# A change to a kernel

A Trainium2 kernel in Tile. Each change is traced through the code before it is run; then its result is given, and at the end why.

## The inputs

From the reference program:

~~~python
kernel_name = 'mk_gnn_resnorm_d1_gnn_r16_9d0d69'
_drawn_inputs = setup_inputs
def setup_inputs(seed: int=0):
    np.random.seed(seed)
    _w = jnp.asarray
    def _rec_inputs():
        import jax
        import jax.numpy as jnp
        _gk = jax.random.key(seed)
        x = -0.0003713 + 1 * jax.random.normal(jax.random.fold_in(_gk, 1), (6250, 256), jnp.float32)
        src = jax.random.randint(jax.random.fold_in(_gk, 2), (100000,), 0, 6250, jnp.int32)
        dst = jax.random.randint(jax.random.fold_in(_gk, 3), (100000,), 0, 6250, jnp.int32)
        _o = jnp.argsort(dst, stable=True)
        src = src[_o]
        dst = dst[_o]
        return (x, src, dst)
    x, src, dst = _rec_inputs()
    def _L0_gnn_setup():
        import jax, jax.numpy as jnp
        import numpy as np
        N_NODES = 3125
        def _gcn_layer(h_in, W, b, src, dst, norm_edge, n_nodes):
            h = h_in @ W
            msg = h[src] * norm_edge[:, None]
            agg = jax.ops.segment_sum(msg, dst, num_segments=n_nodes)
            return agg + b
        key = jax.random.key(seed)
        ks = jax.random.split(key, 8)
        n, c_in, c_out = (N_NODES, 256, 256)
        hid = 2 * c_out
        E = 50000
        x = jax.random.normal(ks[0], (n, c_in), dtype=jnp.float32)
        edge_index = jax.random.randint(ks[1], (2, E), 0, n, dtype=jnp.int64)
        def glorot(k, fan_in, fan_out):
            s = jnp.sqrt(6.0 / (fan_in + fan_out)).astype(jnp.float32)
            return jax.random.uniform(k, (fan_in, fan_out), jnp.float32, -s, s)
        return {'x': x, 'edge_index': edge_index, 'W1': glorot(ks[2], c_in, hid), 'b1': jnp.zeros((hid,), jnp.float32), 'W2': glorot(ks[3], hid, hid), 'b2': jnp.zeros((hid,), jnp.float32), 'W3': glorot(ks[4], hid, c_out), 'b3': jnp.zeros((c_out,), jnp.float32)}
    _L0_gnn_all = _L0_gnn_setup()
    _L0_gnn_in = {k: v for k, v in _L0_gnn_all.items() if k in ('W1', 'b1', 'W2', 'b2', 'W3', 'b3')}
    del _L0_gnn_all
    return {'x': x, 'src': src, 'dst': dst, 'L0_gnn_W1': _L0_gnn_in['W1'], 'L0_gnn_b1': _L0_gnn_in['b1'], 'L0_gnn_W2': _L0_gnn_in['W2'], 'L0_gnn_b2': _L0_gnn_in['b2'], 'L0_gnn_W3': _L0_gnn_in['W3'], 'L0_gnn_b3': _L0_gnn_in['b3']}
def setup_inputs(seed=0):
    import zlib
    import numpy as np
    out = dict(_drawn_inputs(seed))
    spreads = {'L0_gnn_b1': (0.0, 0.267), 'L0_gnn_b2': (0.0, 0.1), 'L0_gnn_b3': (0.0, 0.1)}
    factors = {'L0_gnn_W1': 8.0}
    for name, (base, spread) in spreads.items():
        noise = np.random.default_rng([zlib.crc32(name.encode()), seed]).standard_normal(out[name].shape)
        drawn = base * np.exp(spread * noise) if base else spread * noise
        out[name] = jnp.asarray(drawn.astype(out[name].dtype))
    for name, factor in factors.items():
        out[name] = (out[name] * factor).astype(out[name].dtype)
    return out
~~~

## The kernel

This version passes the check below. Parts that the changes do not touch are left out, as marked.

~~~python
from contextlib import ExitStack
import concourse.bass as bass
import concourse.tile as tile
from concourse import mybir
from concourse.bass import ds
from concourse.masks import make_identity
from concourse._compat import with_exitstack
F32 = mybir.dt.float32
F32R = mybir.dt.float32r
BF16 = mybir.dt.bfloat16
I32 = mybir.dt.int32
U8 = mybir.dt.uint8
AF = mybir.ActivationFunctionType
ALU = mybir.AluOpType
DVE = mybir.EngineType.DVE
SP = mybir.EngineType.SP
POOL = mybir.EngineType.Pool
ACT = mybir.EngineType.Activation
P = 128
EPS = 1e-5
Q = 125
KF = 16
CAP = KF * P
GRP = 10
SOON = 2
LATE = 6
HOTS = 4
MORE = 12
PIECE = 5
SPLIT = ((1, 2, 4), (1, 2, 4), (3, 4, 6))
FEW = 20
TEAM = 3
TEAMS = 2
PACE = 2
HOME = 19
MANY = 29
ALONE = 2
G = 5
GB = Q // G
WIDE = 5
EVEN = Q // 16 * 16
def by_rows(queue, tile_rows, dram_rows, store=False):
    for s in (slice(0, EVEN), slice(EVEN, Q)):
        if store:
            queue.dma_start(out=dram_rows[s], in_=tile_rows[s])
        else:
            queue.dma_start(out=tile_rows[s], in_=dram_rows[s])
@with_exitstack
def general_path(ctx: ExitStack, tc: tile.TileContext, x, flat, wts, load_w3, room, out):
    nc = tc.nc
    w1_sb, w2_sb, w3_sb, b1, b2_sb, b3 = wts
    N, C = x.shape
    HID = w1_sb.shape[2]
    EC = flat.shape[1]
    E = flat.shape[0] * EC
    NB = (N + P - 1) // P
    NPAD = NB * P
    NBIN = NB + 1
    LAST = N - (NB - 1) * P
    NCH = (E + NB * (P - 1)) // P
    NST = NCH + 2
    KC = C // P
    KH = HID // P
    const = ctx.enter_context(tc.tile_pool(name="const", bufs=1))
    dram = ctx.enter_context(tc.tile_pool(name="dram", bufs=1, space=bass.MemoryType.DRAM))
    table0 = dram.tile([NPAD, C], F32, name="table0")
    table1 = dram.tile([NPAD, HID], F32, name="table1")
    table2 = dram.tile([NPAD, C], F32, name="table2")
    binned = dram.tile([P * NST, 1], I32, name="binned")
    b1_sb = const.tile([P, HID], F32, name="b1_sb")
    nc.scalar.dma_start(out=b1_sb, in_=bass.AP(tensor=b1.tensor, offset=b1.offset, ap=[[0, P], [1, HID]]))
    b3_sb = const.tile([P, C], F32, name="b3_sb")
    nc.scalar.dma_start(out=b3_sb, in_=bass.AP(tensor=b3.tensor, offset=b3.offset, ap=[[0, P], [1, C]]))
    agg = const.tile([P, NB, HID], F32, name="agg")
    dinv = const.tile([P, NB], F32, name="dinv")
    ident = const.tile([P, P], F32, name="ident")
    make_identity(nc, ident)
    cols_i = const.tile([P, P], I32, name="cols_i")
    nc.gpsimd.iota(cols_i, pattern=[[1, P]], base=0, channel_multiplier=0)
    cols = const.tile([P, P], F32, name="cols")
    nc.vector.tensor_copy(cols, cols_i)
    ones = const.tile([P, P], F32, name="ones")
    nc.vector.memset(ones, 1.0)
    sidx = const.tile([P, NST], I32, name="sidx")
    dlo = const.tile([P, NST], F32, name="dlo")
    blk_of = const.tile([1, NST], I32, name="blk_of")
    with tc.tile_pool(name="edges", bufs=1) as ep, \
            tc.tile_pool(name="scan", bufs=1) as sp, \
            tc.tile_pool(name="xin", bufs=4) as xp, \
            tc.tile_pool(name="ps_small", bufs=1, space=bass.MemoryType.PSUM) as pss:
        both = room[:, :2 * EC].bitcast(I32).rearrange("p (c t) -> p c t", t=2)
        nc.sync.dma_start(out=both, in_=flat)
        src_i = ep.tile([P, EC], I32, name="src_i", tag="e1")
        nc.vector.tensor_copy(src_i, both[:, :, 0])
        dst_i = ep.tile([P, EC], I32, name="dst_i", tag="e0")
        nc.vector.tensor_copy(dst_i, both[:, :, 1])
        pad = ep.tile([P, NST], I32, name="pad", tag="g0")
        nc.gpsimd.memset(pad, N * 256 + P)
        nc.sync.dma_start(out=binned.rearrange("(p g) o -> p (g o)", p=P), in_=pad)
        upper = ep.tile([P, P], F32, name="upper")
        part_i = ep.tile([P, 1], I32, name="part_i")
        nc.gpsimd.iota(part_i, pattern=[[0, 1]], base=0, channel_multiplier=1)
        part = ep.tile([P, 1], F32, name="part")
        nc.vector.tensor_copy(part, part_i)
        nc.vector.tensor_scalar(upper, cols, part, None, op0=ALU.is_gt)
        upper_eq = ep.tile([P, P], F32, name="upper_eq")
        nc.vector.tensor_scalar(upper_eq, cols, part, None, op0=ALU.is_ge)
        blk_i = ep.tile([P, EC], I32, name="blk_i", tag="e2")
# ... lines 109 to 115 left out
        cnt = ep.tile([P, NBIN], F32, name="cnt")
        for b in range(NBIN):
            eq = sp.tile([P, EC], BF16, name="eq")
            nc.vector.tensor_scalar(eq, blk, float(b), None, op0=ALU.is_equal, op1=ALU.add,
                                    accum_out=cnt[:, b:b + 1])
        tot_ps = pss.tile([P, NBIN], F32, name="tot_ps")
        nc.tensor.matmul(tot_ps, lhsT=ones, rhs=cnt, start=True, stop=True)
        tot_i = ep.tile([P, NBIN], I32, name="tot_i")
        nc.vector.tensor_scalar(tot_i, tot_ps, float(P - 1), None, op0=ALU.add)
        nch_i = ep.tile([P, NBIN], I32, name="nch_i")
        nc.vector.tensor_single_scalar(nch_i, tot_i, 7, op=ALU.logical_shift_right)
        nch = ep.tile([P, NBIN], F32, name="nch")
        nc.vector.tensor_copy(nch, nch_i)
        end = ep.tile([P, NBIN], F32, name="end")
        nc.vector.tensor_tensor_scan(end, ones[:, :NBIN], nch, 0.0, op0=ALU.mult, op1=ALU.add)
        first = ep.tile([P, NBIN], F32, name="first")
        nc.vector.tensor_sub(first, end, nch)
        before_ps = pss.tile([P, NBIN], F32, name="before_ps")
        nc.tensor.matmul(before_ps, lhsT=upper, rhs=cnt, start=True, stop=True)
        base = ep.tile([P, NBIN], F32, name="base")
        nc.vector.tensor_scalar(base, first, float(P), -1.0, op0=ALU.mult, op1=ALU.add)
        off = ep.tile([P, NBIN], F32, name="off")
# ... lines 138 to 140 left out
        for b in range(NBIN):
            mask = sp.tile([P, EC], I32, name="mask")
            nc.vector.tensor_scalar(mask, blk, float(b), None, op0=ALU.is_equal)
            rank = sp.tile([P, EC], F32, name="rank")
            nc.vector.tensor_tensor_scan(rank, ones[:, 0:1].to_broadcast([P, EC]), mask, off[:, b:b + 1], op0=ALU.mult, op1=ALU.add)
            nc.vector.copy_predicated(pos, mask, rank)
        pos_i = ep.tile([P, EC], I32, name="pos_i", tag="e0")
        nc.vector.tensor_copy(pos_i, pos)
        chunk_i = ep.tile([P, EC], I32, name="chunk_i", tag="e1")
        nc.vector.tensor_single_scalar(chunk_i, pos_i, 7, op=ALU.logical_shift_right)
        row_i = ep.tile([P, EC], I32, name="row_i", tag="e2")
# ... lines 152 to 160 left out
        totc_ps = pss.tile([NB, 1], F32, name="totc_ps")
        nc.tensor.matmul(totc_ps, lhsT=cnt[:, :NB], rhs=ones[:, 0:1], start=True, stop=True)
        totc_i = ep.tile([NB, 1], I32, name="totc_i")
        nc.vector.tensor_scalar(totc_i, totc_ps, float(P - 1), None, op0=ALU.add)
        nchc_i = ep.tile([NB, 1], I32, name="nchc_i")
        nc.vector.tensor_single_scalar(nchc_i, totc_i, 7, op=ALU.logical_shift_right)
        nchc = ep.tile([NB, 1], F32, name="nchc")
        nc.vector.tensor_copy(nchc, nchc_i)
        endc_ps = pss.tile([NB, 1], F32, name="endc_ps")
        nc.tensor.matmul(endc_ps, lhsT=upper_eq[:NB, :NB], rhs=nchc, start=True, stop=True)
        endc = ep.tile([NB, 1], F32, name="endc")
        nc.vector.tensor_copy(endc, endc_ps)
        chunk_no = ep.tile([NB, NST], I32, name="chunk_no", tag="g1")
        nc.gpsimd.iota(chunk_no, pattern=[[1, NST]], base=0, channel_multiplier=0)
        ended = ep.tile([NB, NST], F32, name="ended")
        nc.vector.tensor_scalar(ended, chunk_no, endc, None, op0=ALU.is_ge)
        for c0 in range(0, NST, 512):
            c1 = min(NST, c0 + 512)
            bo_ps = pss.tile([1, 512], F32, name="bo_ps")
            nc.tensor.matmul(bo_ps[:, :c1 - c0], lhsT=ones[:NB, 0:1], rhs=ended[:, c0:c1], start=True, stop=True)
            nc.vector.tensor_scalar(blk_of[:, c0:c1], bo_ps[:, :c1 - c0], float(NB - 1), None, op0=ALU.min)
        J = max(j for j in range(1, 25) if EC % j == 0)
        cols_b = ep.tile([P, P], BF16, name="cols_b")
        nc.vector.tensor_copy(cols_b, cols)
        lo_b = ep.tile([P, EC], BF16, name="lo_b")
        nc.vector.tensor_copy(lo_b, lo_i)
        blk_b = ep.tile([P, EC], BF16, name="blk_b")
        nc.vector.tensor_copy(blk_b, blk)
        deg_ps = pss.tile([P, NB], F32, name="deg_ps")
# ... lines 190 to 201 left out
        deg = ep.tile([P, NB], F32, name="deg")
        nc.vector.tensor_scalar(deg, deg_ps, 1.0, None, op0=ALU.add)
        root = ep.tile([P, NB], F32, name="root")
        nc.scalar.activation(root, deg, AF.Sqrt)
        nc.vector.reciprocal(dinv, root)
        real = ep.tile([P, 1], F32, name="real")
        nc.vector.tensor_scalar(real, part, float(LAST), None, op0=ALU.is_lt)
        nc.vector.tensor_mul(dinv[:, NB - 1:NB], dinv[:, NB - 1:NB], real)
        for b in range(NB):
            n = min(P, N - b * P)
            x_t = xp.tile([P, C], F32, name="x_t")
# ... lines 213 to 217 left out
        got = ep.tile([P, NST], I32, name="got", tag="g0")
        nc.sync.dma_start(out=got, in_=binned.rearrange("(p g) o -> p (g o)", p=P))
        nc.vector.tensor_single_scalar(sidx, got, 8, op=ALU.logical_shift_right)
        got_lo = ep.tile([P, NST], I32, name="got_lo", tag="g1")
# ... lines 222 to 224 left out
    onehot = ctx.enter_context(tc.tile_pool(name="onehot", bufs=6))
    work = ctx.enter_context(tc.tile_pool(name="work", bufs=2))
    small = ctx.enter_context(tc.tile_pool(name="small", bufs=4))
    ps_acc = ctx.enter_context(tc.tile_pool(name="ps_acc", bufs=4, space=bass.MemoryType.PSUM))
    ps_tr = ctx.enter_context(tc.tile_pool(name="ps_tr", bufs=2, space=bass.MemoryType.PSUM))
    ps_mm = ctx.enter_context(tc.tile_pool(name="ps_mm", bufs=2, space=bass.MemoryType.PSUM))
    AHEAD = 3
    def aggregate(table, width):
        accs = {}
        def sums(g):
            row = rows[g % len(rows)]
            nc.gpsimd.indirect_dma_start(
                out=row[:, :width], out_offset=None, in_=table,
                in_offset=bass.IndirectOffsetOnAxis(ap=sidx[:, g:g + 1], axis=0))
            hot = onehot.tile([P, P], F32, name="hot")
            nc.vector.tensor_scalar(hot, cols, dlo[:, g:g + 1], None, op0=ALU.is_equal)
            acc = ps_acc.tile([P, HID], F32, name="acc")
            nc.tensor.matmul(acc[:, :width], lhsT=hot, rhs=row[:, :width], start=True, stop=True)
            block = nc.values_load(blk_of[0:1, g:g + 1], engines=[DVE], min_val=0, max_val=NB - 1,
                                   skip_runtime_bounds_check_because="a count of ended bins, clamped to NB - 1")
            accs[g] = acc, block
# ... lines 246 to 253 left out
    def transposed(b, width):
        k_n = width // P
        z = work.tile([P, HID], F32, name="z")
        nc.scalar.activation(z[:, :width], agg[:, b, :width], AF.Copy, scale=dinv[:, b:b + 1])
        zt_ps = ps_tr.tile([P, KH, P], F32, name="zt_ps")
        for k in range(k_n):
            nc.tensor.transpose(zt_ps[:, k, :], z[:, k * P:(k + 1) * P], ident)
        zt = work.tile([P, KH, P], F32, name="zt")
        nc.vector.tensor_copy(zt[:, :k_n], zt_ps[:, :k_n])
        return zt
    aggregate(table0, C)
    for b in range(NB):
        zt = transposed(b, C)
        y_ps = ps_mm.tile([P, HID], F32, name="mm")
        for k in range(KC):
            nc.tensor.matmul(y_ps, lhsT=zt[:, k, :], rhs=w1_sb[:, k, :], start=(k == 0), stop=(k == KC - 1))
        y = work.tile([P, HID], F32, name="y")
# ... lines 271 to 275 left out
    for b in range(NB):
        zt = transposed(b, HID)
        ht_ps = ps_mm.tile([P, KH, P], F32, name="mm")
# ... lines 279 to 282 left out
        ht = work.tile([P, KH, P], F32, name="ht")
        for f in range(KH):
            nc.scalar.activation(ht[:, f, :], ht_ps[:, f, :], AF.Relu, bias=b2_sb[:, f:f + 1])
        u_ps = ps_mm.tile([P, HID], F32, name="mm")
# ... lines 287 to 291 left out
    eps = const.tile([P, 1], F32, name="eps")
    nc.vector.memset(eps, EPS)
    for b in range(NB):
        n = min(P, N - b * P)
        xr = work.tile([P, C], F32, name="xr")
        nc.sync.dma_start(out=xr[:n], in_=x[b * P:b * P + n, :])
        y = work.tile([P, HID], F32, name="y")
        nc.vector.scalar_tensor_tensor(y[:n, :C], agg[:n, b, :C], dinv[:n, b:b + 1], b3_sb[:n],
                                       op0=ALU.mult, op1=ALU.add)
        r = work.tile([P, C], F32, name="r")
        nc.vector.scalar_tensor_tensor(r[:n], y[:n, :C], 0.0, xr[:n], op0=ALU.max, op1=ALU.add)
        stats = small.tile([P, nc.vector.BN_STATS_DIM], F32, name="stats")
        nc.vector.bn_stats(stats[:n], r[:n])
        mv = small.tile([P, nc.vector.BN_AGGR_DIM], F32, name="mv")
        nc.vector.bn_aggr(mv[:n], stats[:n])
        sd = small.tile([P, 1], F32, name="sd")
        nc.scalar.activation(sd[:n], mv[:n, 1:2], AF.Sqrt, bias=eps[:n])
        rs = small.tile([P, 1], F32, name="rs")
        nc.vector.reciprocal(rs[:n], sd[:n])
        o = work.tile([P, C], F32, name="o")
        nc.vector.tensor_scalar(o[:n], r[:n], mv[:n, 0:1], rs[:n], op0=ALU.subtract, op1=ALU.mult)
        nc.scalar.dma_start(out=out[b * P:b * P + n, :], in_=o[:n])
def rows_of(room, g):
    at = g // 10 * 2560 % room.shape[1]
    return room[:Q, at:at + 2560].rearrange("p (b c) -> p b c", b=10)
@with_exitstack
def sorted_path(ctx: ExitStack, tc: tile.TileContext, x, edges, starts, found, wts, biases, room, late, out):
# ... lines 319 to 322 left out
    load_x, late_w, load_w2, load_w3 = late
    N, C = x.shape
    HID = w1_sb.shape[2]
    EC = d.shape[1]
    NB = N // Q
    KC = C // P
    KH = HID // P
    NG = NB // GRP
    CUTS = NB // PIECE
    const = ctx.enter_context(tc.tile_pool(name="sconst", bufs=1))
    dram = ctx.enter_context(tc.tile_pool(name="sdram", bufs=1, space=bass.MemoryType.DRAM))
    tables = [dram.tile([N + 1, w], F32, name=f"tab{i}") for i, w in enumerate((C, HID, C))]
    kept = dram.tile([MANY, Q, NB * Q], U8, name="kept")
    all_parts = const.tile([P, NB, 2 * C], F32R, name="parts")
    parts = all_parts[:Q]
    src = const.tile([P, NB, KF], I32, name="ssrc")
    dlo = const.tile([P, NB, KF + 1], F32, name="sdlo")
    rest = const.tile([P, NG, 2], I32, name="rest")
    dinv = const.tile([Q, NB], F32, name="sdinv")
    spare = const.tile([P, MORE * C], F32, name="spare")
    NW = -(-MANY * GB // Q)
    slots = const.tile([P, NW, 2, Q], BF16, name="slots")
    ps_mat = ctx.enter_context(tc.tile_pool(name="sps_mat", bufs=1, space=bass.MemoryType.PSUM))
    mat_bank = ps_mat.tile([P, HID], F32, name="mat_ps")
    win_bank = ps_mat.tile([P, HID], F32, name="win_ps")
    ident_r = const.tile([P, P], F32R, name="ident_r")
    ident = ident_r.bitcast(F32)
    cols = const.tile([P, P], F32, name="scols")
    own0 = const.tile([Q, 1], F32, name="own0")
    scratch = w2_sb.rearrange("p k n -> p (k n)")
    held, idle = {}, {}
    def free(name, bank=None):
        held[name] -= 1
        if name in idle:
            idle[name].append(bank)
    def take(name, most):
        while held.get(name, 0) >= most:
            yield 1
        held[name] = held.get(name, 0) + 1
    seen = 0
    def all_windows():
        nonlocal seen
        for t in range(NW):
            yield from windows(t)
            seen += 1
    searches = all_windows()
    def windows(t):
# ... lines 370 to 382 left out
        for h in range(2):
# ... lines 384 to 386 left out
            nc.tensor.matmul(row_ps[:Q, :c1 - c0], lhsT=sel, rhs=d[:, c0:c1], start=True, stop=True)
            nc.tensor.matmul(row_ps[:Q, 510:511], lhsT=sel if h else full, rhs=ones, start=True, stop=True)
            yield LATE
            nc.vector.tensor_scalar(below[:, :c1 - c0], row_ps[:Q, :c1 - c0], own, None, op0=ALU.is_lt, op1=ALU.add,
                                    accum_out=in_row[:, h:h + 1])
            nc.vector.tensor_copy(tot[:, h:h + 1], row_ps[:Q, 510:511])
            free("win")
        more = scratch[:Q, 800:801]
        nc.vector.scalar_tensor_tensor(more, in_row[:, 0:1], in_row[:, 1:2], tot[:, 1:2], op0=ALU.add, op1=ALU.mult)
        at = scratch[:Q, 808:809].bitcast(I32)
        nc.vector.scalar_tensor_tensor(at, tot[:, 0:1], float(EC), more, op0=ALU.mult, op1=ALU.add)
        yield LATE
        got = scratch[:Q, 816:1072].bitcast(I32).rearrange("p (e t) -> p e t", t=2)
        nc.gpsimd.indirect_dma_start(
            out=got.rearrange("p e t -> p (e t)"), out_offset=None, in_=edges,
            in_offset=bass.IndirectOffsetOnAxis(ap=at[:, 0:1], axis=0))
        yield LATE
        whole = float(3 << 22)
        raised = scratch[:Q, 1072:1200]
        nc.vector.tensor_scalar(raised, got[:, :, 0], 1.0 / Q, 0.5 / Q - 0.5, op0=ALU.mult, op1=ALU.add)
        nc.vector.tensor_single_scalar(raised, raised, whole, op=ALU.add)
        blk = scratch[:Q, 1200:1328]
# ... lines 409 to 428 left out
    with tc.tile_pool(name="sdeg1", bufs=1) as dp1, tc.tile_pool(name="sdeg", bufs=2) as dp, \
            tc.tile_pool(name="ps_deg", bufs=2, space=bass.MemoryType.PSUM) as psd:
        ed = dp1.tile([P, NB, KF, 2], I32, name="ed")
        last_x = dp1.tile([P, GRP * C], F32, name="last_x")[:Q].rearrange("p (b c) -> p b c", b=GRP)
        def load_edges(eng, queue, blocks):
            for b in blocks:
                at = nc.values_load(starts[0:1, b:b + 1], engines=[eng], min_val=0, max_val=edges.shape[0] - CAP,
                                    skip_runtime_bounds_check_because="a count of edges, behind which CAP more places are filled")
                with nc.allow_non_contiguous_dma(reason="a run of edges over the partitions"):
                    queue.dma_start(out=ed[:, b], in_=edges[ds(at, CAP), :].rearrange("(p j) t -> p j t", p=P))
        def x_of(g):
            return last_x if g == NB - GRP else rows_of(room, g)
        VS = Q + 1
        same = dp1.tile([P, P], F32, name="same")
        keys_i = dp1.tile([P, G * NB], I32, name="keys_i")
        base_i = dp1.tile([P, NB], I32, name="base_i")
        low_i = dp1.tile([P, 2], I32, name="slow_i")
        low = dp1.tile([P, 2], F32, name="slow")
        ones_b = dp1.tile([P, 1], BF16, name="ones_b")
        step = dp1.tile([P, Q], F32, name="step")
        eps = const.tile([P, 1], F32, name="seps")
        zero = dp1.tile([1, HID], F32, name="szero")
        keys = const.tile([P, G * NB], BF16, name="keys")
        own_i = dp1.tile([Q, 1], I32, name="sown_i")
        member = dp1.tile([P, NB], BF16, name="member")
        hot_rest = dp1.tile([P, NG, Q], BF16, name="hot_rest")
        def numbers():
            nc.gpsimd.iota(low_i, pattern=[[-P, 2]], base=0, channel_multiplier=1)
            nc.gpsimd.iota(base_i, pattern=[[Q, NB]], base=0, channel_multiplier=0)
            nc.gpsimd.iota(keys_i, pattern=[[1, G * NB]], base=0, channel_multiplier=0)
            make_identity(nc, same)
            nc.gpsimd.iota(own_i, pattern=[[0, 1]], base=0, channel_multiplier=G)
            nc.gpsimd.memset(ones_b, 1.0)
            nc.gpsimd.memset(eps, EPS)
            nc.gpsimd.memset(zero, 0.0)
            nc.vector.tensor_copy(low, low_i)
        def beyond():
            behind = dp1.tile([P, NB], F32, name="behind")
            nc.vector.tensor_sub(behind, ends, more)
            here = dp1.tile([P, NB], F32, name="here")
            nc.vector.tensor_scalar(here, behind, low[:, 0:1], None, op0=ALU.is_le)
            nc.vector.scalar_tensor_tensor(here, ends, low[:, 0:1], here, op0=ALU.is_gt, op1=ALU.mult)
            nc.vector.scalar_tensor_tensor(behind, line[:, :NB], float(CAP - P * EC), behind, op0=ALU.add, op1=ALU.subtract)
            nc.vector.scalar_tensor_tensor(behind, behind, low[:, 0:1], here, op0=ALU.add, op1=ALU.mult)
            place = dp1.tile([P, NG], F32, name="place")
            nc.vector.reduce_sum(place, behind.rearrange("p (g b) -> p g b", b=GRP), axis=mybir.AxisListType.X)
            place_i = dp1.tile([P, NG], I32, name="place_i")
            nc.vector.tensor_single_scalar(place_i, place, float(P * EC), op=ALU.add)
            for g in range(NG):
                nc.gpsimd.indirect_dma_start(
                    out=rest[:, g], out_offset=None, in_=edges,
                    in_offset=bass.IndirectOffsetOnAxis(ap=place_i[:, g:g + 1], axis=0))
        def rest_counted():
            of = dlo[:, :, KF]
            nc.vector.tensor_tensor(of.rearrange("p (g b) -> p g b", b=GRP), rest[:, :, 1:2].to_broadcast([P, NG, GRP]),
                                    base_i.rearrange("p (g b) -> p g b", b=GRP), op=ALU.subtract)
            nc.vector.tensor_single_scalar(member, of, 0.0, op=ALU.is_ge)
            nc.vector.scalar_tensor_tensor(member, of, float(Q), member, op0=ALU.is_lt, op1=ALU.mult)
            node = dp1.tile([P, NB], F32, name="node")
            nc.vector.tensor_mul(node, of, member)
            nodes = dp1.tile([P, NG], F32, name="nodes")
            nc.vector.reduce_sum(nodes, node.rearrange("p (g b) -> p g b", b=GRP), axis=mybir.AxisListType.X)
            nc.vector.tensor_tensor(hot_rest, cols[:, :Q].unsqueeze(1).to_broadcast([P, NG, Q]),
                                    nodes.unsqueeze(2).to_broadcast([P, NG, Q]), op=ALU.is_equal)
        def counted(g):
            gs = slice(g, g + GRP)
            nc.vector.tensor_tensor(dlo[:, gs, :KF], ed[:, gs, :, 1],
                                    base_i[:, gs].unsqueeze(2).to_broadcast([P, GRP, KF]), op=ALU.subtract)
            near = dp.tile([P, 2, GRP, KF], BF16, name="near")
            nc.vector.tensor_scalar(near[:, 0], dlo[:, gs, :KF], float(Q), float(P), op0=ALU.min, op1=ALU.subtract)
            nc.vector.tensor_scalar(near[:, 1], near[:, 0], -1.0, None, op0=ALU.mult)
            every = cols[:, :VS].unsqueeze(1).to_broadcast([P, GRP, VS])
            full = dp.tile([P, GRP, VS], BF16, name="sfull")
            nc.vector.tensor_tensor(full, every, dlo[:, gs, KF - 1:KF].to_broadcast([P, GRP, VS]), op=ALU.is_gt)
            begun = dp.tile([P, GRP, VS], BF16, name="begun")
            nc.vector.tensor_tensor(begun, every, dlo[:, gs, 0:1].to_broadcast([P, GRP, VS]), op=ALU.is_gt)
            part_ps = psd.tile([VS, GRP, KF], F32, name="part_ps")
            full_ps = psd.tile([VS, GRP], F32, name="full_ps")
            for b in range(GRP):
                nc.tensor.matmul(part_ps[:, b, :], lhsT=begun[:, b, :], rhs=near[:, 0, b, :], start=True, stop=False)
                nc.tensor.matmul(part_ps[:, b, :], lhsT=full[:, b, :], rhs=near[:, 1, b, :], start=False, stop=True)
                nc.tensor.matmul(full_ps[:, b:b + 1], lhsT=full[:, b, :], rhs=ones_b, start=True, stop=True)
            yield
            if g == 0:
                rest_counted()
            below = dp.tile([VS, GRP, KF], F32, name="sbelow")
            nc.vector.tensor_scalar(below, part_ps, low[:VS, 1:2], None, op0=ALU.is_lt)
            n_part = dp.tile([VS, GRP], F32, name="n_part")
            nc.vector.reduce_sum(n_part, below, axis=mybir.AxisListType.X)
            n_below = dp.tile([VS, GRP], F32, name="n_below")
            nc.vector.scalar_tensor_tensor(n_below, full_ps, float(KF), n_part, op0=ALU.mult, op1=ALU.add)
            deg_ps = psd.tile([Q, GRP], F32, name="sdeg_ps")
            nc.tensor.matmul(deg_ps, lhsT=step[:VS, :], rhs=n_below, start=True, stop=False)
            nc.tensor.matmul(deg_ps, lhsT=hot_rest[:, g // GRP, :], rhs=member[:, gs], start=False, stop=True)
            root = dp.tile([Q, GRP], F32, name="sroot")
            nc.scalar.activation(root, deg_ps, AF.Sqrt, bias=1.0)
            yield
            nc.vector.reciprocal(dinv[:, gs], root)
            v = x_of(g)
            for b in range(GRP):
                nc.scalar.activation(v[:, b, :], v[:, b, :], AF.Copy, scale=dinv[:, g + b:g + b + 1])
                if b % 5 == 4:
                    by_rows(nc.sync, v[:, b - 4:b + 1, :],
                            tables[0][(g + b - 4) * Q:(g + b + 1) * Q, :].rearrange("(b p) c -> p b c", p=Q), store=True)
            yield
        def in_parts(g):
            gs = slice(g, g + GRP)
            nc.scalar.copy(parts[:, gs, :C], x_of(g))
            nc.vector.tensor_sub(parts[:, gs, C:], x_of(g), parts[:, gs, :C].bitcast(F32))
        with tc.manual_schedule():
            load_edges(SP, nc.sync, [g + b for g in range(0, NB, GRP) for b in range(4)])
            load_edges(ACT, nc.scalar, [g + b for g in range(0, NB, GRP) for b in range(4, 8)])
            numbers()
            load_edges(POOL, nc.gpsimd, range(8, GRP))
            beyond()
            load_edges(POOL, nc.gpsimd, [g + b for g in range(GRP, NB, GRP) for b in range(8, GRP)])
            load_x(nc.scalar, rows_of(room, 2 * GRP), 2 * GRP)
            load_x(nc.sync, rows_of(room, 3 * GRP), 3 * GRP)
            load_x(nc.sync, last_x, NB - GRP)
# ... lines 548 to 553 left out
            idle_slots = 0
            def search():
                nonlocal idle_slots
                if idle_slots > 0:
                    idle_slots -= 1
                else:
                    idle_slots = next(searches) // 2
            stages = [counted(g) for g in range(0, NB, GRP)]
            for k in range(NG + 2):
                for g in range(min(k, NG - 1), max(0, k - 2) - 1, -1):
                    next(stages[g])
                    if k > 0:
                        search()
                if k == NG - 1:
                    nc.vector.tensor_copy(src, ed[:, :, :, 0])
            for g in range(2 * GRP, NB, GRP):
                in_parts(g)
                search()
            late_w()
            nc.vector.tensor_copy(keys, keys_i)
    MW = -(-NB * Q // 4 // 8) * 8
    places = made, *used, _ = [room[:Q, n * MW:(n + 1) * MW].bitcast(U8)[:, :NB * Q].rearrange("p (k v) -> p k v", v=Q)
                              for n in range(4)]
    first_rows = [room[:, at:at + C] for at in range(4 * MW, room.shape[1] - C + 1, C)]
    spare_rows = [spare[:, at:at + C] for at in range(0, MORE * C, C)]
    first_rows = spare_rows + first_rows
    pair = KH * 2 * Q
    zt2, ht2 = [room[:, room.shape[1] - n * pair:][:, :pair].rearrange("p (k v) -> p k v", v=2 * Q) for n in (2, 1)]
    wide_rows = [room[:, at:at + HID] for at in range(MW, room.shape[1] - 2 * pair - HID + 1, HID)]
    wide_rows += [spare[:, at:at + HID] for at in range(0, MORE * C, HID)]
# ... lines 584 to 586 left out
    onehot = ctx.enter_context(tc.tile_pool(name="sonehot", bufs=3))
    work = ctx.enter_context(tc.tile_pool(name="swork", bufs=2))
    small = ctx.enter_context(tc.tile_pool(name="ssmall", bufs=4))
    early = ctx.enter_context(ExitStack())
    pairs = early.enter_context(tc.tile_pool(name="spairs", bufs=2))
    one = early.enter_context(ExitStack())
    turned = one.enter_context(tc.tile_pool(name="sturned", bufs=2))
    pieces = one.enter_context(tc.tile_pool(name="spieces", bufs=3))
    split = one.enter_context(tc.tile_pool(name="sfirst_split", bufs=3))
    b1_sb = one.enter_context(tc.tile_pool(name="sbias", bufs=1)).tile([P, HID], F32, name="sb1")
    nc.sync.dma_start(out=b1_sb, in_=bass.AP(tensor=b1.tensor, offset=b1.offset, ap=[[0, P], [1, HID]]))
    ps_cols = ctx.enter_context(tc.tile_pool(name="sps_cols", bufs=1, space=bass.MemoryType.PSUM))
    near = ps_cols.tile([P, 512], F32, name="near_cols")
    near_cols = near[:, :G * NB]
    nc.vector.tensor_copy(near_cols, keys)
    ps_sum = ctx.enter_context(tc.tile_pool(name="sps_sum", bufs=1, space=bass.MemoryType.PSUM))
    accs = [ps_sum.tile([P, HID], F32, name=f"sacc{n}") for n in range(3)]
    mm_bank = ps_sum.tile([P, HID], F32, name="smm")
    tr_bank = ps_sum.tile([P, HID], F32, name="str")
    count_banks = {"mat": mat_bank, "win": win_bank, "tr": tr_bank}
    def counts(blocks, places, banks, rush=0, at_once=False):
        def compared(out, numbers):
            shape = list(out.shape)
            nc.vector.tensor_tensor(out, near_cols[:, :shape[2]].unsqueeze(1).to_broadcast(shape),
                                    numbers.unsqueeze(2).to_broadcast(shape), op=ALU.is_equal)
# ... lines 612 to 628 left out
        for s in range(total + 4):
# ... lines 630 to 632 left out
            if s < total and s % WIDE == 0:
                t, w = divmod(blocks[s // GB] * GB + s % GB, Q)
                hot_lo = pairs.tile([P, WIDE, Q], BF16, name="hot_lo")
                hot_key = pairs.tile([P, WIDE, G * NB], BF16, name="hot_key")
# ... lines 637 to 673 left out
    def carved(words):
        nonlocal cut
        cut += words
        assert cut <= tail.shape[1]
        return tail[:, cut - words:cut]
    RING = 4
# ... lines 680 to 689 left out
        def fetch_counts(g):
            for n, b in enumerate(groups[g]):
                by_rows(nc.sync, team_used[n].rearrange("p k v -> p (k v)"), kept[b])
        def load(p):
            if 2 * p < len(units):
                k = units[2 * p][1]
                by_rows(nc.sync, streamed[p % RING], tables[1][k * Q:(k + 2) * Q, :].rearrange("(b p) c -> p b c", p=Q))
        def piece(g, c, n):
            nc.scalar.copy(team_pieces[(g * CUTS + c) % 2][n], team_used[n][:, c * PIECE:(c + 1) * PIECE, :])
        def half(u, h):
            if u < len(units):
                to, row = both_parts[u % 3], streamed[u // 2 % RING][:, u % 2, :]
                if h == 0:
                    nc.scalar.copy(to[:, :HID], row)
                else:
                    nc.vector.tensor_sub(to[:, HID:], row, to[:, :HID].bitcast(F32))
# ... lines 706 to 762 left out
    def ahead_of_time():
# ... lines 764 to 768 left out
        def converted(c):
            piece = split.tile([P, 2 * HID], F32R, name="halves")[:Q, :PIECE * Q].rearrange("p (k v) -> p k v", v=Q)
            nc.scalar.copy(piece, made[:, c * PIECE:(c + 1) * PIECE, :])
            return piece
# ... lines 773 to 782 left out
    def fetch_first():
        by_rows(nc.sync, made.rearrange("p k v -> p (k v)"), kept[many[0]])
        yield 1
    def fetch(b, chunk):
        by_rows(nc.sync, used[len(there) % 2].rearrange("p k v -> p (k v)"), kept[b])
        there.append(chunk)
    team_ended = [None]
    def layer(i, width, gathered, dense, after, rows, first=0, spacing=1.0, extras=(), filler=None):
# ... lines 791 to 808 left out
        def go_fixed(chunk):
            for item in list(fixed):
                if item[0] <= chunk:
                    wait = next(item[1], None)
                    if wait is None:
                        fixed.remove(item)
                    else:
                        item[0] = chunk + wait
        def go(chunk):
            for item in list(going):
                if item[0] <= chunk + late:
                    wait = next(item[1], None)
                    if wait is None:
                        going.remove(item)
                    else:
                        item[0] = chunk + late + min(wait, item[2])
        def need(chunk, name, most):
            nonlocal late
            while held.get(name, 0) >= most:
                late += 1
                go(chunk)
            held[name] = held.get(name, 0) + 1
        def ended(chunk, b, acc, bank="acc"):
            most = LATE if chunk < total - 2 * KF else 1
            going.append([chunk + late + min(SOON if i == 1 else LATE, most), after(b, acc, bank), most])
            for item in going:
                item[2] = most
        team_ended[0] = lambda b, acc, bank: ended(now, b, acc, bank)
        hots = []
        def more_hots():
            c0 = len(hots) * HOTS
            n = min(HOTS, len(gathered) * (KF + 1) - c0)
            if n > 0:
                at = gathered[0] * (KF + 1) + c0
                hot = onehot.tile([P, HOTS, Q], F32R, name="shot")
                nc.vector.tensor_tensor(hot[:, :n], near_cols[:, :Q].unsqueeze(1).to_broadcast([P, n, Q]),
                                        dlo.rearrange("p b j -> p (b j)")[:, at:at + n].unsqueeze(2).to_broadcast([P, n, Q]),
                                        op=ALU.is_equal)
                hots.append(hot)
        def converted(m, c):
            piece = pieces.tile([Q, PIECE, Q], F32R, name="piece")
            convert = nc.vector.tensor_copy if i == 2 and c % 4 == 1 else nc.scalar.copy
            made_or_read = places[m % len(places)] if i == 0 else used[m % 2] if m else made
            convert(piece, made_or_read[:, c * PIECE:(c + 1) * PIECE, :])
            return piece
# ... lines 854 to 856 left out
        def halved(c):
            return 0 <= c < total and items[c][1] is not None and (i == 2 or items[c][2] % (4, 8)[i] > 0)
        acc = None
        shared, rows = rows[:2], rows[2:]
        def gather(c):
            nonlocal turn
            n, b, j = items[c]
            if b is None:
                row, at = shared[n % 2], rest[:, n, 0:1]
            else:
                row, at = rows[turn % len(rows)], src[:, b, j:j + 1]
                landed[c] = row
                turn += 1
            nc.gpsimd.indirect_dma_start(out=row, out_offset=None, in_=tables[i],
                                         in_offset=bass.IndirectOffsetOnAxis(ap=at, axis=0))
# ... lines 872 to 903 left out
        with tc.manual_schedule():
            more_hots()
            for chunk in range(total + lag):
# ... lines 907 to 909 left out
                if halved(chunk - hi_lag):
                    halves = split_rows[chunk - hi_lag] = split.tile([P, 2 * width], F32R, name="halves")
# ... lines 912 to 955 left out
    def borrowed(rows, width):
        nonlocal turn
        row = rows[turn % len(rows)]
        turn += 1
        return row[:Q, :width]
    def transposed(z, width, got, bank=None):
        if bank is None:
            yield from take("tr", 1)
            bank = tr_bank
        zt_ps = bank[:, :KH * Q].rearrange("p (k v) -> p k v", v=Q)
        for k in range(width // P):
            nc.tensor.transpose(zt_ps[:, k, :], z[:, k * P:(k + 1) * P], ident[:Q, :Q])
        free("zs")
        got.append(zt_ps)
    def after1(b, acc, bank):
        got = []
        yield from take("zs", 2)
        zs = work.tile([Q, HID], F32, name="szs")
# ... lines 974 to 981 left out
        zt = turned.tile([P, KC, Q], F32, name="szt")
# ... lines 983 to 992 left out
        y = work.tile([Q, HID], F32, name="st")
# ... lines 994 to 996 left out
        nc.scalar.activation(y, y, AF.Relu, scale=dinv[:, b:b + 1])
        by_rows(nc.sync, y, tables[1][b * Q:(b + 1) * Q, :], store=True)
    def after2(b, acc, bank):
        got = []
        soon = SOON + 2
# ... lines 1002 to 1009 left out
        zs = work.tile([Q, HID], F32, name="szs")
# ... lines 1011 to 1061 left out
        u = work.tile([Q, HID], F32, name="st").rearrange("p (h c) -> p h c", h=2)
# ... lines 1063 to 1080 left out
    def after3(b, acc, bank):
# ... lines 1082 to 1084 left out
        y = work.tile([Q, HID], F32, name="szs")[:, :C]
# ... lines 1086 to 1089 left out
        r_o = work.tile([Q, HID], F32, name="st")
# ... lines 1091 to 1093 left out
        stats = small.tile([Q, nc.vector.BN_STATS_DIM], F32, name="sstats")
        nc.vector.bn_stats(stats, r)
        mv = small.tile([Q, nc.vector.BN_AGGR_DIM], F32, name="smv")
        nc.vector.bn_aggr(mv, stats)
        sd = small.tile([Q, 1], F32, name="ssd")
        nc.scalar.activation(sd, mv[:, 1:2], AF.Sqrt, bias=eps[:Q])
        yield SOON
        rs = small.tile([Q, 1], F32, name="srs")
        nc.vector.reciprocal(rs, sd)
        nc.vector.tensor_scalar(o, r, mv[:, 0:1], rs, op0=ALU.subtract, op1=ALU.mult)
        free("y")
        by_rows(nc.scalar, o, out[b * Q:(b + 1) * Q, :], store=True)
    now = 0
    few, many, every = list(range(FEW)), list(range(MANY)), list(range(NB))
    def steps(b):
        return (NB - b) * KF + NG - b // GRP
    def first_parts():
        for g in (GRP, 0):
            gs = slice(g, g + GRP)
            nc.scalar.copy(parts[:, gs, :C], rows_of(room, g))
            yield 1
            nc.vector.tensor_sub(parts[:, gs, C:], rows_of(room, g), parts[:, gs, :C].bitcast(F32))
            yield 1
    first = 28
    spacing = (steps(FEW) - first - 12) / FEW
    layer(0, C, every[FEW:], few, after1, first_rows, first, spacing, [(0, first_parts()), (0, searches), (1, counts(few, places, ("mat", "win"), GB, True))])
    def last_weights():
        load_w2()
        load_w3()
        yield 1
    one.close()
    two = early.enter_context(ExitStack())
    split = two.enter_context(tc.tile_pool(name="swide_split", bufs=4))
    own_row = two.enter_context(tc.tile_pool(name="sown_row", bufs=1)).tile([P, HID], F32, name="own_row")[:Q]
    groups = [every[g * TEAM:(g + 1) * TEAM] for g in range(TEAMS)]
    gap = (steps(TEAM * TEAMS) - 60) // (MANY - FEW)
    layer(1, HID, every[TEAM * TEAMS:], [], after2, wide_rows,
          extras=[(5, last_weights()), (1, teams(groups)), (20, home())]
# ... lines 1132 to 1137 left out
    b3_sb = ctx.enter_context(tc.tile_pool(name="slate_bias", bufs=1)).tile([P, C], F32, name="sb3")
    nc.sync.dma_start(out=b3_sb, in_=bass.AP(tensor=b3.tensor, offset=b3.offset, ap=[[0, P], [1, C]]))
    pieces = ctx.enter_context(tc.tile_pool(name="slate_pieces", bufs=4))
    split = ctx.enter_context(tc.tile_pool(name="ssplit", bufs=4))
    spacing = (steps(MANY) - 14) / (MANY - begun / NB)
    layer(2, C, every[MANY:], many, after3, last_rows, 4, spacing)
@with_exitstack
def kernel_body(ctx: ExitStack, tc: tile.TileContext, x, edges, dst, w1, b1, w2, b2, w3, b3, out):
    nc = tc.nc
    N, C = x.shape
    HID = w1.shape[1]
    NB = N // Q
    NT = NB + 1
    EC = (edges.shape[0] - CAP) // P
    KC = C // P
    KH = HID // P
    flat = edges[:P * EC, :].rearrange("(p c) t -> p c t", p=P)
    wpool = ctx.enter_context(tc.tile_pool(name="weights", bufs=1))
    w13 = wpool.tile([P, KC * HID], F32, name="w13")
    w1_sb = w13.rearrange("p (k n) -> p k n", n=HID)
    w3_sb = w13.rearrange("p (k n) -> p k n", n=C)
    w2_sb = wpool.tile([P, KH, HID], F32, name="w2_sb")
    b2_sb = wpool.tile([P, KH], F32, name="b2_sb")
    room = wpool.tile([P, 40 * C], F32, name="room")
    d = wpool.tile([P, EC], F32, name="d")
    nxt = wpool.tile([P, 1], F32, name="nxt")
    ones = wpool.tile([P, 1], F32, name="fones")
    starts = wpool.tile([1, NT], I32, name="starts")
    other = wpool.tile([1, 1], I32, name="other")
    line = wpool.tile([P, NT], F32, name="line")
    more = wpool.tile([P, NB], F32, name="more")
    ends = wpool.tile([P, NB], F32, name="ends")
    with tc.tile_pool(name="find", bufs=1) as fp, \
            tc.tile_pool(name="ps_find", bufs=1, space=bass.MemoryType.PSUM) as psf:
        d_i = fp.tile([P, EC], I32, name="d_i")
        next_i = fp.tile([P, 1], I32, name="next_i")
        far_i = fp.tile([P, EC], I32, name="far_i")
        def load_x(queue, to, g):
            by_rows(queue, to, x[g * Q:(g + GRP) * Q, :].rearrange("(b p) c -> p b c", p=Q))
        def late_w():
            with nc.allow_non_contiguous_dma(reason="one bias per partition"):
                nc.sync.dma_start(out=b2_sb, in_=b2.rearrange("(k p) -> p k", p=P))
            nc.sync.dma_start(out=w1_sb, in_=w1.rearrange("(k p) n -> p k n", p=P))
        def load_w2():
            nc.sync.dma_start(out=w2_sb, in_=w2.rearrange("(k p) n -> p k n", p=P))
        def load_w3():
            nc.sync.dma_start(out=w3_sb, in_=w3.rearrange("(k p) n -> p k n", p=P))
        thr_i = fp.tile([P, NT], I32, name="thr_i")
        thr = fp.tile([P, NT], F32, name="thr")
        own_i = fp.tile([NT, 1], I32, name="own_i")
        own = fp.tile([NT, 1], F32, name="own_thr")
        ident = fp.tile([P, P], F32, name="fident")
        within = fp.tile([P, NB], F32, name="within")
        warm = fp.tile([1, 1], F32, name="warm")
        with tc.manual_schedule():
            nc.sync.dma_start(out=d_i, in_=dst[:P * EC].rearrange("(p c) -> p c", p=P))
            with nc.allow_non_contiguous_dma(reason="the first of each row"):
                nc.scalar.dma_start(out=next_i, in_=dst[EC:EC + P * EC].rearrange("(p c) -> p c", p=P)[:, 0:1])
            nc.sync.dma_start(out=far_i, in_=dst[P:P + P * EC].rearrange("(p c) -> p c", p=P))
            for g in range(0, 2 * GRP, GRP):
                load_x(nc.scalar, rows_of(room, g), g)
            nc.gpsimd.iota(thr_i, pattern=[[Q, NT]], base=0, channel_multiplier=0)
            nc.gpsimd.iota(own_i, pattern=[[0, 1]], base=0, channel_multiplier=Q)
# ... lines 1201 to 1210 left out
            full = fp.tile([P, NT], F32, name="full")
            nc.vector.tensor_scalar(full, thr, nxt, None, op0=ALU.is_gt)
            sel = fp.tile([P, NT], F32, name="sel")
            nc.vector.scalar_tensor_tensor(sel, thr, d[:, 0:1], full, op0=ALU.is_gt, op1=ALU.subtract)
            half = (EC + 1) // 2
            row_ps = [psf.tile([NT, half], F32, name=f"row_ps{h}") for h in range(2)]
            tot_ps = psf.tile([NT, 2], F32, name="ftot_ps")
# ... lines 1218 to 1222 left out
            falls = fp.tile([P, 2, EC], F32, name="falls")
# ... lines 1224 to 1226 left out
            parts = fp.tile([NT, 2], F32, name="parts")
            for h in range(2):
                c0, c1 = h * half, min(EC, (h + 1) * half)
                below = fp.tile([NT, half], F32, name=f"below{h}")
                nc.vector.tensor_scalar(below[:, :c1 - c0], row_ps[h][:, :c1 - c0], own, None, op0=ALU.is_lt, op1=ALU.add,
                                        accum_out=parts[:, h:h + 1])
            tot = fp.tile([NT, 2], F32, name="ftot")
            nc.vector.tensor_copy(tot, tot_ps)
            in_row = fp.tile([NT, 1], F32, name="in_row")
            nc.vector.scalar_tensor_tensor(in_row, parts[:, 0:1], parts[:, 1:2], tot[:, 1:2], op0=ALU.add, op1=ALU.mult)
            at = fp.tile([NT, P], F32, name="at")
            nc.vector.scalar_tensor_tensor(at, tot[:, 0:1].to_broadcast([NT, P]), float(EC),
                                           in_row.to_broadcast([NT, P]), op0=ALU.mult, op1=ALU.add)
            line_ps = psf.tile([P, NT], F32, name="line_ps")
            nc.tensor.matmul(line_ps, lhsT=at, rhs=ident[:NT, :NT], start=True, stop=True)
            bad = fp.tile([P, 1], F32, name="bad")
            nc.vector.reduce_sum(bad, falls, axis=mybir.AxisListType.XY)
            bad_ps = psf.tile([1, 1], F32, name="bad_ps")
# ... lines 1245 to 1247 left out
            length = fp.tile([P, NB], F32, name="length")
# ... lines 1249 to 1251 left out
            over = fp.tile([1, NB], F32, name="over")
            n_over = fp.tile([1, 1], F32, name="n_over")
# ... lines 1254 to 1264 left out
_INS = ["x", "edges", "dst", "L0_gnn_W1", "L0_gnn_b1", "L0_gnn_W2", "L0_gnn_b2", "L0_gnn_W3", "L0_gnn_b3"]
def kernel(**inputs):
# ... lines 1267 to 1283 left out
    for name in _INS:
        a = arrays[name]
        feeds[f"in_{name}"] = a
        args.append(nc.dram_tensor(f"in_{name}", a.shape, mybir.dt.from_np(a.dtype), kind="ExternalInput").ap())
    args.append(nc.dram_tensor("out_0", inputs["x"].shape, F32, kind="ExternalOutput").ap())
# ... lines 1289 to 1293 left out
~~~

## The check

Each version is built for the chip and then run in the instruction-level simulator with its race detector on. The run must end, and the outputs must be finite and agree with the reference within bounds. A version can fail by a data race, a semaphore race, a deadlock, NaN or inf, wrong values, a read of memory that it has not written, or a refusal by the build. The simulator fills memory that was never written with NaN and refuses most reads of bytes that still belong to an earlier tile. Tile gives a tile its slot at its first write; tiles of one tag take their slots in the order in which the code first writes them, while other ready work may be reordered; a deadlock over slots is found when the kernel is built.

## Change 1, to the kernel above

~~~diff
--- before.py
+++ after.py
@@ -395,7 +395,7 @@
         nc.vector.scalar_tensor_tensor(more, in_row[:, 0:1], in_row[:, 1:2], tot[:, 1:2], op0=ALU.add, op1=ALU.mult)
         at = scratch[:Q, 808:809].bitcast(I32)
         nc.vector.scalar_tensor_tensor(at, tot[:, 0:1], float(EC), more, op0=ALU.mult, op1=ALU.add)
-        yield LATE
+        yield LATE if t == 0 else 4 * LATE
         got = scratch[:Q, 816:1072].bitcast(I32).rearrange("p (e t) -> p e t", t=2)
         nc.gpsimd.indirect_dma_start(
             out=got.rearrange("p e t -> p (e t)"), out_offset=None, in_=edges,
@@ -526,7 +526,10 @@
             nc.vector.reciprocal(dinv[:, gs], root)
             v = x_of(g)
             for b in range(GRP):
-                nc.scalar.activation(v[:, b, :], v[:, b, :], AF.Copy, scale=dinv[:, g + b:g + b + 1])
+                if g >= 2 * GRP and b % 2:
+                    nc.vector.tensor_scalar(v[:, b, :], v[:, b, :], dinv[:, g + b:g + b + 1], None, op0=ALU.mult)
+                else:
+                    nc.scalar.activation(v[:, b, :], v[:, b, :], AF.Copy, scale=dinv[:, g + b:g + b + 1])
                 if b % 5 == 4:
                     by_rows(nc.sync, v[:, b - 4:b + 1, :],
                             tables[0][(g + b - 4) * Q:(g + b + 1) * Q, :].rearrange("(b p) c -> p b c", p=Q), store=True)
@@ -536,15 +539,17 @@
             nc.scalar.copy(parts[:, gs, :C], x_of(g))
             nc.vector.tensor_sub(parts[:, gs, C:], x_of(g), parts[:, gs, :C].bitcast(F32))
         with tc.manual_schedule():
-            load_edges(SP, nc.sync, [g + b for g in range(0, NB, GRP) for b in range(4)])
-            load_edges(ACT, nc.scalar, [g + b for g in range(0, NB, GRP) for b in range(4, 8)])
+            soon, later = range(0, 3 * GRP, GRP), range(3 * GRP, NB, GRP)
+            load_edges(SP, nc.sync, [g + b for g in soon for b in range(4)])
+            load_x(nc.sync, rows_of(room, 3 * GRP), 3 * GRP)
+            load_edges(SP, nc.sync, [g + b for g in later for b in range(4)])
+            load_edges(ACT, nc.scalar, [g + b for g in soon for b in range(4, 8)])
+            load_x(nc.scalar, last_x, NB - GRP)
+            load_edges(ACT, nc.scalar, [g + b for g in later for b in range(4, 8)])
             numbers()
             load_edges(POOL, nc.gpsimd, range(8, GRP))
             beyond()
             load_edges(POOL, nc.gpsimd, [g + b for g in range(GRP, NB, GRP) for b in range(8, GRP)])
-            load_x(nc.scalar, rows_of(room, 2 * GRP), 2 * GRP)
-            load_x(nc.sync, rows_of(room, 3 * GRP), 3 * GRP)
-            load_x(nc.sync, last_x, NB - GRP)
             for table in tables:
                 nc.sync.dma_start(out=table[N:N + 1, :], in_=zero[:, :table.shape[1]])
             nc.vector.tensor_copy(cols, keys_i[:, :P])
@@ -560,15 +565,17 @@
                     idle_slots = next(searches) // 2
             stages = [counted(g) for g in range(0, NB, GRP)]
             for k in range(NG + 2):
-                for g in range(min(k, NG - 1), max(0, k - 2) - 1, -1):
-                    next(stages[g])
-                    if k > 0:
-                        search()
+                for g in (k, k - 2, k - 1):
+                    if 0 <= g < NG:
+                        next(stages[g])
+                        if k > 0:
+                            search()
                 if k == NG - 1:
                     nc.vector.tensor_copy(src, ed[:, :, :, 0])
+            while seen == 0:
+                next(searches)
             for g in range(2 * GRP, NB, GRP):
                 in_parts(g)
-                search()
             late_w()
             nc.vector.tensor_copy(keys, keys_i)
     MW = -(-NB * Q // 4 // 8) * 8
@@ -1107,16 +1114,18 @@
     few, many, every = list(range(FEW)), list(range(MANY)), list(range(NB))
     def steps(b):
         return (NB - b) * KF + NG - b // GRP
-    def first_parts():
-        for g in (GRP, 0):
-            gs = slice(g, g + GRP)
-            nc.scalar.copy(parts[:, gs, :C], rows_of(room, g))
-            yield 1
-            nc.vector.tensor_sub(parts[:, gs, C:], rows_of(room, g), parts[:, gs, :C].bitcast(F32))
-            yield 1
-    first = 28
+    def other_parts():
+        for g in (0, GRP):
+            for h in range(0, GRP, PIECE):
+                gs = slice(g + h, g + h + PIECE)
+                held_x = x_of(g)[:, h:h + PIECE]
+                nc.scalar.copy(parts[:, gs, :C], held_x)
+                yield 1
+                nc.vector.tensor_sub(parts[:, gs, C:], held_x, parts[:, gs, :C].bitcast(F32))
+                yield 1
+    first = 16
     spacing = (steps(FEW) - first - 12) / FEW
-    layer(0, C, every[FEW:], few, after1, first_rows, first, spacing, [(0, first_parts()), (0, searches), (1, counts(few, places, ("mat", "win"), GB, True))])
+    layer(0, C, every[FEW:], few, after1, first_rows, first, spacing, [(0, other_parts()), (0, searches), (1, counts(few, places, ("mat", "win"), GB, True))])
     def last_weights():
         load_w2()
         load_w3()
@@ -1194,7 +1203,7 @@
             with nc.allow_non_contiguous_dma(reason="the first of each row"):
                 nc.scalar.dma_start(out=next_i, in_=dst[EC:EC + P * EC].rearrange("(p c) -> p c", p=P)[:, 0:1])
             nc.sync.dma_start(out=far_i, in_=dst[P:P + P * EC].rearrange("(p c) -> p c", p=P))
-            for g in range(0, 2 * GRP, GRP):
+            for g in range(0, 3 * GRP, GRP):
                 load_x(nc.scalar, rows_of(room, g), g)
             nc.gpsimd.iota(thr_i, pattern=[[Q, NT]], base=0, channel_multiplier=0)
             nc.gpsimd.iota(own_i, pattern=[[0, 1]], base=0, channel_multiplier=Q)
~~~

### Trace

1. Hunks in diff order.
   - `windows`: `yield LATE` before the edge gather becomes 24 steps when `t > 0`. Touches `scratch` (`w2_sb`) and the bank name "win".
   - `counted`: for `g >= 20`, odd `b` scales `v[:, b, :]` on VectorE instead of ScalarE. Touches `room` or `last_x`, and `dinv`.
   - Loads: edge loads are split into `soon` and `later`. x groups 30 and 40 load between them, group 40 now from the scalar queue; the load of group 20 is removed here.
   - Stage loop: order within a trip becomes `k, k-2, k-1`. `while seen == 0: next(searches)` is added, and `search()` leaves the `in_parts` loop.
   - `first_parts` becomes `other_parts`: groups 0 then 10 in halves of five blocks. `first` goes from 28 to 16.
   - `kernel_body`: `range(0, 3 * GRP, GRP)` also loads group 20 early.

2. Sizes: N = 6250, NB = 50, NG = 5, C = 256, `room` has 10240 columns. `rows_of` gives columns 0, 2560, 5120 and 7680 for g = 0, 10, 20 and 30. At g = 40 it would wrap to 0, but `x_of` returns `last_x` there.

3. Who writes x before it is read? Group 20 is now written in `kernel_body` to columns 5120:7680, beside groups 0 and 10, into the `room` passed to the sorted path. Group 30 goes by `nc.sync`, group 40 by `nc.scalar`. All five groups have a load under the right name. The general path puts its edge view at `room[:, :2 * EC]`, about 1564 columns, inside group 0's range, so the extra load does not meet that view. Its later rows are left out, but writes to the tile `room` are tracked as those to groups 0 and 10 are.

4. Edge coverage. SP: `soon` is 0, 10, 20 and `later` is 30, 40, each with b 0..3. ACT has the same with 4..7. POOL is unchanged with 8 and 9. All 50 blocks are loaded once. Each queue now has x loads between edge loads; these have no producer among the later instructions, so no circular wait arises.

5. Stage loop by hand. `counted` yields three times.
   - k = 0: stage 1 of group index 0.
   - k = 1: stage 1 of 1; index -1 is skipped; stage 2 of 0, which runs `rest_counted()`.
   - k = 2: stage 1 of 2, stage 3 of 0, stage 2 of 1.
   - k = 4: stage 1 of 4, stage 3 of 2, stage 2 of 3, then `src` is copied with all of `ed` issued.
   - k = 5: stage 3 of 3, stage 2 of 4. k = 6: stage 3 of 4.
   
   Every generator gets exactly three `next` calls and ends suspended at its last `yield`, so no StopIteration.

6. Can two slots deadlock or be overwritten in the new order? `part_ps` and `full_ps` of k reuse the slots of k-2, whose readers were stage 2 at trip k-1, already emitted. `sroot` of index k-1 reuses that of k-3, read in stage 3 at trip k-1. `near`, `sfull` and `begun` of k-2 were read in their own stage 1. Two buffers suffice. PSUM stays at three tags by two slots plus `mat_ps` and `win_ps`, eight banks.

7. The VectorE scaling: input and output are the same fp32 SBUF slice on partitions 0..124, and the scalar `dinv[:, g + b:g + b + 1]` is `[125, 1]` fp32 from partition 0. Start quadrants agree, so the Trainium skill's hazard of two inputs in different quadrants does not arise. Input and output coincide exactly; its warning concerns partial overlap. `nc.vector.reciprocal(dinv[:, gs], root)` is on the same engine just before. The skill says a pointer scalar can be stale without a semaphore there, but Tile generates the waits from tracked accesses. The store at `b % 5 == 4` follows both engines' writes to its five blocks.

8. Does `while seen == 0` terminate? `all_windows` does `seen += 1` after each `windows(t)`. Before this point 14 `search()` calls occur; a LATE yield gives `idle_slots = 3`, one advance per four calls, so about four advances. In this phase only `searches` is advanced; `counts` has not started. Printed holds of "win" are given back by `free("win")` inside the h loop. So the loop reaches the end of window 0, increments, and goes on to window 1's first yield (or exits sooner). NW = ceil(29 * 25 / 125) = 6, so it is not exhausted.

9. Does the tail of window 0, formerly possibly run in layer 0, need something not yet made? The printed tail uses `edges`, `scratch`, `got`. `slots`, the banks, `ident` and `cols` are declared earlier, with `cols` copied from `keys_i` before the stage loop. Lines 370 to 382 and 409 to 428 are left out and are not guessed at.

10. Longer delay for windows 1..5: 18 more steps each, 90 in all, against steps(20) = 30 * 16 + 5 - 2 = 483 chunks. One window serves 125 / 25 = 5 blocks, consumed over 5 * 22.75 = 114 chunks. Printed yields per window are two of 6, one of 24 and one of 6, so 42 plus unseen ones. That keeps ahead. `load_w2` over `scratch` stays in layer 1's extras.

11. Does `counts` overwrite x before `other_parts` reads it? MW = ceil(1562 / 8) * 8 = 1568. The four places span columns 0:1568, :3136, :4704 and :6272. Group 0 is read at chunks 0, 1, 2, 3; group 10 at 4, 5, 6, 7. The old code read group 0 at chunks 2 and 3, so place 0 is released no later. Place 1 reaches into group 10 (from 2560) and is for block 1, after the 25 units of block 0. At two units a chunk that would be chunk 13, beyond 7. Place 3 reaches 6272, in group 20, already converted by `in_parts`. `counts` starts at chunk 1 and may now start at once because window 0 is seen; its loop of `total + 4` suggests a lag of a few units. `other_parts` also stands earlier in the extras list, so at equal chunk its read is emitted first. The pace lines are left out.

12. Are `parts` complete before a dense product reads all 50 blocks? Groups 20, 30 and 40 are written in the manual schedule, groups 0 and 10 by chunk 7, and the first dense block is at 16. `x_of` in `other_parts` is called with 0 and 10 only, so the closed pool's `last_x` is not touched. `held_x` and the `parts` slice are both `[125, 5, 256]`.

13. Is block 0 counted by chunk 16? Twenty blocks of 25 units are 500 units, more than the chunks before the last dense block starts (16 + 19 * 22.75 = 448), so the existing pace must exceed one unit a chunk. At two a chunk, block 0 needs about 13 chunks and a lag, finishing near 16. Formerly 17 `search()` calls gave only five advances, so window 0's end could fall in layer 0; finishing it beforehand accounts for an earlier `first`. Whether a guard waits for the counts lies in left-out lines.

14. Weighing: loads, stage order, slots, operands and parts all close on printed lines. The riskiest new access is the conversion of `made` from about chunk 16, with the write of `made` over group 0 next. For the latter the closing line is `for g in (0, GRP)`, listed ahead of `counts`. If the first conversion came before the last unit was written, finite wrong values would appear. The numbers fit the earlier end of window 0, so a pass is forecast, with wrong values as the main alternative.

Verdict before the run: it passes the check (chance of passing: 75 in 100).

### Result

The version passed the check. It also gave the right result on a Trainium2 chip.

## Why change 1 passed

A near version deadlocked:

~~~text
DeadlockException: Deadlock detected!
  line 1298, in kernel: with tile.TileContext(nc) as tc:
~~~

From that version to this one:

~~~diff
--- before.py
+++ after.py
@@ -575,5 +575,5 @@
             while seen == 0:
                 next(searches)
-            for g in (2 * GRP, 3 * GRP):
+            for g in range(2 * GRP, NB, GRP):
                 in_parts(g)
             late_w()
@@ -1116,5 +1116,5 @@
         return (NB - b) * KF + NG - b // GRP
     def other_parts():
-        for g in (0, GRP, NB - GRP):
+        for g in (0, GRP):
             for h in range(0, GRP, PIECE):
                 gs = slice(g + h, g + h + PIECE)
~~~

The weak place is the lifetime of `last_x`. It is a tile of `sdeg1`, whose `with` closes after the stage loop. The pools opened next (`sonehot`, `swork` and others) can be placed on the bytes of `sdeg1`.

In this version `for g in range(2 * GRP, NB, GRP): in_parts(g)` reads groups 20, 30 and 40 inside that `with`. The later `for g in (0, GRP)` reaches only `rows_of(room, g)`, since `x_of` returns `last_x` at `NB - GRP` = 40 alone. `room` lives in `weights` and stays open.

The near version left group 40 out of `in_parts` and read it in `other_parts`, inside layer 0. A tile's release depends on all its accessors. That release then waits for a read emitted behind new tiles, such as the first `shot` of `more_hots()`, which can need the freed bytes. In layer 0's manual schedule those writes cannot move behind the read, so each waits for the other. This gives `Deadlock detected!`, raised where the `TileContext` is used. The message names no pair; the tile that took the bytes is likely `shot` or another tile first written in layer 0 before that read. The release rule comes from Tile, the order from the code.

The trace in hindsight. The forecast was right. Step 12 decided it: all groups are in `parts` in time, and `x_of` gets only 0 and 10, "so the closed pool's `last_x` is not touched". That is the place where the near version broke.

Step 4 is false in "Each queue now has x loads between edge loads": SP and ACT do, one each (groups 30 and 40), while POOL has none.

Recounted and holding: 14 `search()` calls, 483 chunks, spacing 22.75, `MW` 1568, eight banks in step 6.

Steps 11 and 13 guess two units a chunk, and step 9 stops at left-out lines of `windows`. Step 14 ranked `made` as the riskiest access and does not name `last_x`; the pass settles that doubt for these inputs.

To carry over. When a change moves a read of a tile to later code, check whether the tile's pool has closed by then. A release that waits for that read can deadlock with new tiles written earlier in a manual schedule on the same bytes.
